# A change to a kernel

A Trainium2 kernel in raw Bass. Each change is traced through the code before it is run; then its result is given, and at the end why.

## The kernel

This version passes the check below. Parts that the changes do not touch are left out, as marked.

~~~python
from contextlib import ExitStack
import concourse.bass as bass
from concourse import mybir
P = 128
BANK = 512
ALU = mybir.AluOpType
ACT = mybir.ActivationFunctionType
AX = mybir.AxisListType
F32 = mybir.dt.float32
F16 = mybir.dt.float16
BF16 = mybir.dt.bfloat16
I32 = mybir.dt.int32
# ... lines 13 to 18 left out
H_SCALE = 8.0
ADJ_SCALE = 256.0
SUP_SCALE = 64.0
class Tile:
    def __init__(self, half, odd):
        self.half, self.odd = half, odd
        self.n = half * 2 + odd
        self.fixed = isinstance(half, int)
    def __add__(self, k):
        return Tile(self.half + (self.odd + k) // 2, (self.odd + k) % 2)
    def within(self, a, b):
        return not self.fixed or a <= self.n < b
def fixed(n):
    return Tile(n // 2, n % 2)
def over_tiles(eng, step, first, loop, tail, end):
    for n in range(first, loop):
        step(fixed(n))
    if tail > loop:
        with eng.Fori(loop // 2, tail // 2) as i:
            step(Tile(i, 0))
            step(Tile(i, 1))
    for n in range(tail, end):
        step(fixed(n))
def wait(eng, sem, count):
    if not isinstance(count, int) or count > 0:
        eng.wait_ge(sem, count)
# ... lines 45 to 55 stand in the diff
    LAST = N - (T - 1) * P
    assert D == BANK and T % 2 == 0 and T >= 12 and 96 < LAST < P
    with ExitStack() as ctx:
        def sb(name, shape, dt):
            return ctx.enter_context(nc.sbuf_tensor(name, shape, dt))
        NP = T * P
        mem = {
            "x1": sb("x1", [P, T, D], F32),
            "sup": sb("sup", [P, T * D], F32),
            "work": sb("work", [P, 4 * NP], F32),
            "ident": sb("ident", [P, P], F32),
# ... lines 67 to 97 stand in the diff
        def sem(name):
            return ctx.enter_context(nc.semaphore(name))
        x1, ident, ones, bias = mem["x1"], mem["ident"], mem["ones"], mem["bias"]
        rstd, nmr, rows_out, h, flag = mem["rstd"], mem["nmr"], mem["rows_out"], mem["h"], mem["flag"]
        sup = [mem["sup"][:, k * T * D // 2:(k + 1) * T * D // 2].bitcast(F16)
               .rearrange("p (t d) -> p t d", d=D) for k in range(2)]
        sup_hi, sup_lo = sup
        work = mem["work"]
        adj_raw = [work[:, k * NP:(k + 1) * NP] for k in range(2)]
# ... lines 107 to 114 stand in the diff
        hT_lo = mem["hT"][:, 2 * D:4 * D].rearrange("p (k d) -> p k d", k=2)
        bn6 = sb("bn6", [P, 2, 6], F32)
        mv = sb("mv", [P, 2, 2], F32)
        ve = sb("ve", [P, 2], F32)
# ... lines 119 to 132 stand in the diff
        blank = sem("blank")
        ident_done = sem("ident_done")
        ones_done = sem("ones_done")
        w_hi_done = sem("w_hi_done")
        w_lo_done = sem("w_lo_done")
        linked = sem("linked")
        var_done = sem("var_done")
        root_done = sem("root_done")
        stat_done = sem("stat_done")
        h_done = sem("h_done")
        hT_done = sem("hT_done")
        hhi_done = sem("hhi_done")
        hlo_done = sem("hlo_done")
        sup_done = sem("sup_done")
# ... lines 147 to 155 stand in the diff
        h2_done = sem("h2_done")
        rows_done = sem("rows_done")
        row_ones = sem("row_ones")
# ... lines 159 to 171 stand in the diff
            load_x(fixed(0))
            load_x(fixed(1))
            sp.dma_start(w_raw, w0.rearrange("(c p) n -> p c n", p=P)).then_inc(w_in, 16)
# ... lines 175 to 198 stand in the diff
        @block.gpsimd
        def _(pool):
            nc.gpsimd.memset(ident[:], 0.0).then_inc(blank, 1)
            pool.wait_ge(blank, 1)
            nc.gpsimd.affine_select(out=ident[:], in_=ident[:], compare_op=ALU.not_equal, fill=1.0, base=0,
                                    pattern=[[-1, P]], channel_multiplier=1).then_inc(ident_done, 1)
            pool.wait_ge(bias_in, 16)
            def add_bias(t):
                pool.wait_ge(h_done, t.n + 1)
                nc.gpsimd.tensor_tensor(x1[:, t.n, :], x1[:, t.n, :], bias[:], ALU.add).then_inc(bias_added, 1)
            def add_rows(t):
# ... lines 210 to 215 stand in the diff
        def _(act):
            def root(n, count):
                act.wait_ge(var_done, count)
                nc.scalar.activation(sd[:, 0:n], ve[:, 0:n], ACT.Sqrt).then_inc(root_done, 1)
            def normalize(t):
                act.wait_ge(stat_done, t.half + 1)
                wait(act, hT_done, t.n - 1)
                nc.scalar.activation(h[:, t.odd, :], x1[:, t.n, :], ACT.Relu, bias=nmr[:, bass.ds(t.n, 1)],
                                     scale=rstd[:, bass.ds(t.n, 1)]).then_inc(h_done, 1)
# ... lines 225 to 256 stand in the diff
                nc.scalar.activation(rows_out[:, t.odd, :], x1[:, t.n, :], ACT.Relu,
# ... lines 258 to 271 stand in the diff
        def _(dve):
            def link(ins, count):
                ins.then_inc(linked, 1)
                dve.wait_ge(linked, count)
            def hold():
                nc.vector.memset(held[:], 0.0)
            def statistics(first, n, base):
                hold()
                for k in range(n):
                    ins = nc.vector.bn_stats(bn6[:, k, :], x1[:, first.n + k, :])
                link(ins, base + 1)
                hold()
                for k in range(n):
                    ins = nc.vector.bn_aggr(mv[:, k, :], bn6[:, k, :])
                link(ins, base + 2)
                nc.vector.tensor_scalar(ve[:, 0:n], mv[:, 0:n, 1], EPS, None, ALU.add).then_inc(var_done, 1)
            def scales(first, n, base, count):
                dve.wait_ge(root_done, count)
                link(nc.vector.reciprocal(r0[:, 0:n], sd[:, 0:n]), base + 3)
                link(nc.vector.tensor_tensor(r1[:, 0:n], r0[:, 0:n], r0[:, 0:n], ALU.mult), base + 4)
                link(nc.vector.tensor_tensor(r1[:, 0:n], r1[:, 0:n], ve[:, 0:n], ALU.mult), base + 5)
                link(nc.vector.tensor_scalar(r1[:, 0:n], r1[:, 0:n], -0.5, 1.5, ALU.mult, ALU.add), base + 6)
                link(nc.vector.tensor_tensor(rstd[:, bass.ds(first.n, n)], r0[:, 0:n], r1[:, 0:n], ALU.mult),
                     base + 7)
                nc.vector.scalar_tensor_tensor(out=nmr[:, bass.ds(first.n, n)], in0=mv[:, 0:n, 0], scalar=-1.0,
                                               in1=rstd[:, bass.ds(first.n, n)], op0=ALU.mult,
                                               op1=ALU.mult).then_inc(stat_done, 1)
            LINKS = 7
            nc.vector.memset(x1[96:P, T - 1, :], 0.0)
            for k in range(2):
                ins = nc.vector.memset(adj_raw[k][:, N:NP], 0.0)
            ins.then_inc(padded, 1)
# ... lines 304 to 374 stand in the diff
        @block.tensor
        def _(pe):
            def transpose_h(t):
                pe.wait_ge(h_done, t.n + 1)
                wait(pe, hlo_done, t.n - 1)
                for c in range(C):
                    mm = nc.tensor.transpose(ps_hT[t.odd][:, c * P:(c + 1) * P], h[:, t.odd, c * P:(c + 1) * P],
                                             ident[:])
                mm.then_inc(hT_done, 1)
            def times_w(t):
                pe.wait_ge(hlo_done, t.n + 1)
# ... lines 386 to 417 stand in the diff
                if s.within(-1, T - 1):
                    transpose_h(s + 1)
                if s.fixed and s.n == 0:
# ... lines 421 to 442 stand in the diff
    NP = T * P
    LAST = N - (T - 1) * P
    DK = D // HEADS
    E = pairs.shape[0]
    EROWS = max(r for r in range(1, P + 1) if E % r == 0)
    ECOLS = E // EROWS
    COLS = [(c, min(BANK, NP - c)) for c in range(0, NP, BANK)]
    assert N * N < 1 << 24
    assert DK == 64
    with ExitStack() as ctx:
        def sb(name, shape, dt):
            return ctx.enter_context(nc.sbuf_tensor(name, shape, dt))
        def sem(name):
            return ctx.enter_context(nc.semaphore(name))
        x1, ident, ones = mem["x1"], mem["ident"], mem["ones"]
        rstd, nmr = mem["rstd"], mem["nmr"]
# ... lines 459 to 465 stand in the diff
        x1_tile = mem["h"][:, 1, :]
        h2T = mem["hT"][:, 0:2 * D].bitcast(F32)
        qT = mem["hT"][:, 2 * D:4 * D].bitcast(F32)
        wide = [x1[:].rearrange("p t d -> p (t d)")[:, k * NP:(k + 1) * NP] for k in range(4)]
        bias_of, scale_of, score, factor = wide
        off_diag = mem["bias"][:, 0:P]
        diag = mem["bias"][:, P:2 * P]
        meanT = mem["bias"][:, 2 * P:3 * P]
        bqT = sb("bqT", [P, C], F32)
        bkT = sb("bkT", [P, C], F32)
        pair_ids = sb("pair_ids", [EROWS, ECOLS, 2], I32)
        places = sb("places", [EROWS, ECOLS], U32)
        place = sb("place", [EROWS, 1], U32)
        held = sb("held_scatter", [P, 1], F32)
        top = sb("top", [P, 1], F32)
        minus_top = sb("minus_top", [P, 1], F32)
        total = sb("total", [P, 1], F32)
        share = sb("share", [P, 1], F32)
# ... lines 484 to 490 stand in the diff
        wT_done = sem("wT_done")
        wT_kept = sem("wT_kept")
        h2_made = sem("h2_made")
        h2_kept = sem("h2_kept")
        h2T_done = sem("h2T_done")
        h2T_kept = sem("h2T_kept")
# ... lines 497 to 508 left out
        qh_kept = sem("qh_kept")
# ... lines 510 to 515 left out
        exp_done = sem("exp_done")
        factor_done = sem("factor_done")
        meanT_done = sem("meanT_done")
        meanT_kept = sem("meanT_kept")
        mean_used = sem("mean_used")
# ... lines 521 to 526 stand in the diff
        def _(sp):
            sp.dma_start(pair_ids[:], pairs.rearrange("(p c) k -> p c k", p=EROWS)).then_inc(small_in, 16)
            for k in range(C):
                sp.dma_start(bqT[:, k:k + 1], bq.rearrange("(c p a) -> c p a", p=P, a=1)[k]).then_inc(small_in, 16)
                sp.dma_start(bkT[:, k:k + 1], bk.rearrange("(c p a) -> c p a", p=P, a=1)[k]).then_inc(small_in, 16)
            sp.dma_start(x1_dram[0:(T - 1) * P, :].rearrange("(t p) d -> p t d", p=P),
                         x1[:, 0:T - 1, :]).then_inc(x1_saved, 16)
            sp.dma_start(x1_dram[(T - 1) * P:N, :], x1[0:LAST, T - 1, :]).then_inc(x1_saved, 16)
            for n in range(2 * C):
                w = wk if n < C else wq
                wait(sp, wT_done, n)
                sp.dma_start(w_rows, w[(n % C) * P:(n % C + 1) * P, :]).then_inc(w_rows_in, 16)
            sp.wait_ge(wide_clear, 1)
            with sp.Fori(0, T - 1) as t:
                sp.dma_start(listed_rows[bass.ds(t * P, P), :], score[:, 0:N]).then_inc(zeros_stored, 16)
            sp.dma_start(listed_rows[(T - 1) * P:N, :], score[0:LAST, 0:N]).then_inc(zeros_stored, 16)
            sp.wait_ge(zeros_stored, 16 * T)
            sp.wait_ge(scattered, 16 * ECOLS)
            def tile(t, rows):
                wait(sp, result_done, t)
                for a, b in row_parts(rows):
                    at = bass.ds(t * P + a, b - a)
                    sp.dma_start(bias_of[a:b, 0:N], adj[at, :]).then_inc(tile_in, 16)
                    sp.dma_start(scale_of[a:b, 0:N], listed_rows[at, :]).then_inc(tile_in, 16)
                    sp.dma_start(x1_tile[a:b, :], x1_dram[at, :]).then_inc(tile_in, 16)
                sp.wait_ge(result_done, t + 1)
                for a, b in row_parts(rows):
                    sp.dma_start(out[bass.ds(t * P + a, b - a), :], result[a:b, :]).then_inc(result_stored, 16)
# ... lines 555 to 558 left out
            sp.wait_ge(result_stored, 16 * (T - 1 + len(row_parts(LAST))))
        @block.gpsimd
        def _(pool):
# ... lines 562 to 564 left out
            for block_, fill in ((off_diag, 0.0), (diag, SELF_SCORE)):
                ins = nc.gpsimd.affine_select(out=block_, in_=block_, compare_op=ALU.not_equal, fill=fill, base=0,
                                              pattern=[[-1, P]], channel_multiplier=1)
            ins.then_inc(diag_done, 1)
            pool.wait_ge(places_done, 1)
            pool.wait_ge(zeros_stored, 16 * T)
            def scatter(j):
                wait(pool, scattered, j * 16)
                nc.gpsimd.tensor_copy(place[:], places[:, bass.ds(j, 1)]).then_inc(place_done, 1)
                pool.wait_ge(place_done, j + 1)
                nc.gpsimd.tensor_tensor(held[:], ones[:], ones[:], ALU.mult)
                nc.gpsimd.indirect_dma_start(out=listed_dram, in_=ones[0:EROWS, :], in_offset=None,
                                             out_offset=bass.IndirectOffsetOnAxis(ap=place[:], axis=0)
# ... lines 578 to 583 left out
        def _(act):
            def make_h2(t):
                wait(act, h2T_done, t)
                wait(act, h2_kept, t)
                nc.scalar.activation(h2_tile, x1[:, t, :], ACT.Relu, bias=nmr[:, bass.ds(t, 1)],
                                     scale=rstd[:, bass.ds(t, 1)]).then_inc(h2_made, 1)
                act.wait_ge(h2_made, t + 1)
                nc.scalar.activation(h2[:, t, :], h2_tile, ACT.Copy).then_inc(h2_kept, 1)
# ... lines 592 to 594 left out
            def tile(t):
                act.wait_ge(qh_done, t)
                nc.scalar.activation(h2_tile, h2[:, t, :], ACT.Copy).then_inc(q_tile, 1)
                for head in range(HEADS):
                    act.wait_ge(top_done, t * HEADS + head + 1)
# ... lines 600 to 605 stand in the diff
        def _(dve):
            for n in range(2 * C):
# ... lines 608 to 621 stand in the diff
                                                  bkT[:, c:c + 1], None, ALU.add)
                ins.then_inc(k_kept, 1)
            keep_k(0)
            with dve.Fori(1, T) as t:
                keep_k(t)
            dve.wait_ge(x1_saved, 32)
            dve.wait_ge(h2_kept, T)
            nc.vector.memset(x1[:], 0.0).then_inc(wide_clear, 1)
# ... lines 630 to 632 left out
            def tile(t, loads):
                made = [0]
                def link(ins):
                    made[0] += 1
                    ins.then_inc(chain, 1)
# ... lines 638 to 644 stand in the diff
                    ins = nc.vector.tensor_scalar(qT[:, c * P:(c + 1) * P], ps_P[:, c * P:(c + 1) * P],
                                                  bqT[:, c:c + 1], None, ALU.add)
                ins.then_inc(q_kept, 1)
                dve.wait_ge(tile_in, loads)
                link(nc.vector.tensor_scalar(bias_of, bias_of, 1.0, None, ALU.is_equal))
                link(nc.vector.scalar_tensor_tensor(out=scale_of, in0=scale_of, scalar=float(DK) ** -0.5,
                                                    in1=bias_of, op0=ALU.mult, op1=ALU.mult))
                link(nc.vector.tensor_scalar(bias_of, bias_of, -1.0, MASKED, ALU.add, ALU.mult))
                here = bass.ds(t * P, P)
                nc.vector.tensor_tensor(scale_of[:, here], scale_of[:, here], off_diag, ALU.mult)
                link(nc.vector.tensor_tensor(bias_of[:, here], bias_of[:, here], off_diag, ALU.mult))
                link(nc.vector.tensor_tensor(bias_of[:, here], bias_of[:, here], diag, ALU.add))
# ... lines 657 to 663 stand in the diff
                    link(nc.vector.tensor_tensor(score, score, bias_of, ALU.add))
                    link(nc.vector.tensor_reduce(top[:], score, AX.X, ALU.max))
                    nc.vector.tensor_scalar(minus_top[:], top[:], -1.0, None, ALU.mult).then_inc(top_done, 1)
                    dve.wait_ge(exp_done, t * HEADS + head + 1)
                    link(nc.vector.reciprocal(share[:], total[:]))
                    link(nc.vector.tensor_scalar(share[:], share[:], 1.0 / HEADS, None, ALU.mult))
                    if head == 0:
                        ins = nc.vector.tensor_scalar(factor, score, share[:], None, ALU.mult)
                    else:
                        ins = nc.vector.scalar_tensor_tensor(out=factor, in0=score, scalar=share[:], in1=factor,
                                                             op0=ALU.mult, op1=ALU.add)
                    ins.then_inc(factor_done, 1)
                    dve.wait_ge(factor_done, t * HEADS + head + 1)
                for j in range(T):
                    dve.wait_ge(meanT_done, t * T + j + 1)
                    wait(dve, mean_used, t * T + j)
# ... lines 680 to 686 stand in the diff
            tile(T - 1, 16 * LOADS * (T - 1 + len(row_parts(LAST))))
        @block.tensor
        def _(pe):
            for n in range(2 * C):
                pe.wait_ge(w_rows_in, 16 * (n + 1))
                wait(pe, wT_kept, n)
                for c in range(C):
                    mm = nc.tensor.transpose(ps_T[:, c * P:(c + 1) * P], w_rows[:, c * P:(c + 1) * P], ident[:])
                mm.then_inc(wT_done, 1)
            pe.wait_ge(wT_kept, 2 * C)
            def transpose_h2(done):
                for c in range(C):
                    mm = nc.tensor.transpose(ps_T[:, c * P:(c + 1) * P], h2_tile[:, c * P:(c + 1) * P], ident[:])
                mm.then_inc(done, 1)
            def project(wT, done):
                for c in range(C):
                    for k in range(C):
                        mm = nc.tensor.matmul(ps_P[:, c * P:(c + 1) * P], wT[:, k, c * P:(c + 1) * P],
                                              h2T[:, k * P:(k + 1) * P], start=(k == 0), stop=(k == C - 1))
                mm.then_inc(done, 1)
            def keys(t):
                pe.wait_ge(h2_made, t + 1)
                wait(pe, h2T_kept, t)
                transpose_h2(h2T_done)
                pe.wait_ge(h2T_kept, t + 1)
                wait(pe, k_kept, t)
# ... lines 713 to 717 left out
            pe.wait_ge(h2_kept, T)
            def tile(t):
                pe.wait_ge(q_tile, t + 1)
                wait(pe, qh_kept, t)
                transpose_h2(qh_done)
                pe.wait_ge(qh_kept, t + 1)
                wait(pe, q_kept, t)
                project(wqT, q_done)
                pe.wait_ge(q_kept, t + 1)
                for head in range(HEADS):
# ... lines 728 to 734 stand in the diff
                    wait(pe, meanT_kept, t * T + j)
                    nc.tensor.transpose(ps_M[:, 0:P], factor[:, j * P:(j + 1) * P], ident[:]).then_inc(meanT_done, 1)
# ... lines 737 to 743 stand in the diff
                tile(t)
_INS = ['x', 'adj', 'L0_gnn_weight', 'L0_gnn_bias', 'L1_gnn_rel_pair_index', 'L1_gnn_Wq', 'L1_gnn_bq',
        'L1_gnn_Wk', 'L1_gnn_bk']
def kernel(**inputs):
    import numpy as _np
# ... lines 749 to 753 left out
    for name in _INS:
        a = _np.ascontiguousarray(inputs[name])
        arrays[f"in_{name}_dram"] = a
        args.append(nc.dram_tensor(f"in_{name}_dram", a.shape, _mybir.dt.from_np(a.dtype), kind="ExternalInput").ap())
    args.append(nc.dram_tensor("out_0_dram", inputs['x'].shape, _mybir.dt.float32, kind="ExternalOutput").ap())
# ... lines 759 to 761 left out
~~~

## The check

Each version is built for the chip and then run in the instruction-level simulator with its race detector on. The run must end, and the outputs must be finite and agree with the reference within bounds. A version can fail by a data race, a semaphore race, a deadlock, NaN or inf, wrong values, a read of memory that it has not written, or a refusal by the build. The simulator fills memory that was never written with NaN and refuses most reads of bytes that still belong to an earlier tile.

## Change 1, to the kernel above

~~~diff
--- before.py
+++ after.py
@@ -45,11 +45,6 @@
 def row_parts(rows):
     full = rows - rows % 16
     return [(a, b) for a, b in ((0, full), (full, rows)) if b > a]
-def groups_of(blocks):
-    n = -(-blocks // 4)
-    n += n % 2
-    sizes = [blocks // n + (k < blocks % n) for k in range(n)]
-    return [(sum(sizes[:k]), sizes[k]) for k in range(n)]
 def gnn_kernel(nc, x, adj, w0, b0, pairs, wq, bq, wk, bk, out):
     N, D = x.shape
     T = -(-N // P)
@@ -67,31 +62,28 @@
             "ones": sb("ones", [P, 1], F32),
             "rstd": sb("rstd", [P, T], F32),
             "nmr": sb("nmr", [P, T], F32),
-            "weights": sb("weights", [P, 8 * D], F32),
+            "halves": sb("halves", [P, NP], F32),
+            "weights": sb("weights", [P, 4 * D], F32),
             "rows_out": sb("rows_out", [P, 2, D], F32),
             "h": sb("h", [P, 2, D], F32),
             "hT": sb("hT", [P, 4 * D], F16),
             "bias": sb("bias", [P, D], F32),
             "flag": sb("flag", [1, 1], I32),
         }
-        banks = [ctx.enter_context(nc.psum_tensor(f"bank{k}", [P, BANK], F32)) for k in range(8)]
-        layer0_and_diagonal(nc, mem, banks, x, adj, w0, b0, out)
+        psum = ctx.enter_context(nc.psum_tensor("psum", [P, 8, BANK], F32))
+        layer0_and_diagonal(nc, mem, psum, x, adj, w0, b0, out)
         ones_found = nc.values_load(mem["flag"][0:1, 0:1], min_val=0, max_val=P * NP)
         with nc.If(ones_found > 0):
-            attention_layer(nc, mem, banks, adj, pairs, wq, bq, wk, bk, out)
-def layer0_and_diagonal(nc, mem, banks, x, adj, w0, b0, out):
+            attention_layer(nc, mem, psum, adj, pairs, wq, bq, wk, bk, out)
+def layer0_and_diagonal(nc, mem, psum, x, adj, w0, b0, out):
     N, D = x.shape
     C = D // P
     T = -(-N // P)
     NP = T * P
     LAST = N - (T - 1) * P
-    GROUPS = groups_of(T)
-    G = len(GROUPS)
-    FIRST, LOOP = -4, 2
-    TAIL = T - 6
-    EARLY = {}
-    for g in range(G):
-        EARLY.setdefault(TAIL + g * 6 // G, []).append(g)
+    HALVES = 2
+    S_STEPS = (-4, 2, T - 6, T + 1)
+    M_STEPS = (-1, 2, T - 4, T)
     with ExitStack() as ctx:
         def sb(name, shape, dt):
             return ctx.enter_context(nc.sbuf_tensor(name, shape, dt))
@@ -107,8 +99,10 @@
         at = [work[:, (2 + k) * NP:(3 + k) * NP].bitcast(F16) for k in range(2)]
         at_hi = [a[:, 0:NP] for a in at]
         at_lo = [a[:, NP:2 * NP] for a in at]
-        w_raw = mem["weights"][:, 0:C * D].rearrange("p (c d) -> p c d", c=C)
-        w_halves = mem["weights"][:, C * D:2 * C * D].bitcast(F16)
+        nat_hi, nat_lo = (mem["halves"][:, k * NP // 2:(k + 1) * NP // 2].bitcast(F16) for k in range(2))
+        w_raw = adj_raw[1][:, 0:C * D].rearrange("p (c d) -> p c d", c=C)
+        scaled0 = work[:, 3 * NP:4 * NP]
+        w_halves = mem["weights"][:].bitcast(F16)
         w_hi = w_halves[:, 0:C * D].rearrange("p (c d) -> p c d", c=C)
         w_lo = w_halves[:, C * D:2 * C * D].rearrange("p (c d) -> p c d", c=C)
         hT_hi = mem["hT"][:, 0:2 * D].rearrange("p (k d) -> p k d", k=2)
@@ -119,14 +113,16 @@
         sd = sb("sd", [P, 2], F32)
         r0 = sb("r0", [P, 2], F32)
         r1 = sb("r1", [P, 2], F32)
-        is_one = sb("is_one", [P, max(n for _, n in GROUPS) * P], BF16)
-        ones_seen = sb("ones_seen", [P, T * G], F32)
+        ones_seen = sb("ones_seen", [P, T * HALVES], F32)
         held = sb("held", [P, 1], F32)
         ones_of_row = sb("ones_of_row", [P, 1], F32)
-        ps_hT, ps_sup, ps_adj, ps_acc = banks[0:2], banks[2:4], banks[4:6], banks[6:8]
+        ps_hT, ps_sup, ps_acc = ([psum[:, b + k, :] for k in range(2)] for b in (0, 2, 4))
+        ps_flag = psum[0:1, 6, 0:1]
+        is_one = psum[:, 0:4, :].rearrange("p b n -> p (b n)")[:, 0:NP // HALVES]
         x_in = [sem(f"x_in{k}") for k in range(2)]
         adj_in = [sem(f"adj_in{k}") for k in range(2)]
         stored = [sem(f"stored{k}") for k in range(2)]
+        passed = sem("passed")
         w_in = sem("w_in")
         bias_in = sem("bias_in")
         padded = sem("padded")
@@ -147,9 +143,11 @@
         shi_done = sem("shi_done")
         slo_done = sem("slo_done")
         bias_added = sem("bias_added")
-        adjT_done = sem("adjT_done")
+        scaled0_done = sem("scaled0_done")
         ahi_done = sem("ahi_done")
         alo_done = sem("alo_done")
+        hiT_in = [sem(f"hiT_in{k}") for k in range(2)]
+        loT_in = [sem(f"loT_in{k}") for k in range(2)]
         counted = sem("counted")
         acc_done = sem("acc_done")
         x1_done = sem("x1_done")
@@ -159,13 +157,15 @@
         all_ones = sem("all_ones")
         flag_done = sem("flag_done")
         block = ctx.enter_context(nc.Block())
+        def last(t):
+            return t.fixed and t.n == T - 1
         def parts(t):
-            return row_parts(LAST if t.fixed and t.n == T - 1 else P)
+            return row_parts(LAST if last(t) else P)
         @block.sync
         def _(sp):
             def load_x(t):
                 wait(sp, x_in[t.odd], t.half * 16)
-                if t.fixed and t.n == T - 1:
+                if last(t):
                     sp.wait_ge(padded, 1)
                 for a, b in parts(t):
                     sp.dma_start(x1[a:b, t.n, :], x[bass.ds(t.n * P + a, b - a), :]).then_inc(x_in[t.odd], 16)
@@ -175,24 +175,35 @@
             sp.dma_start(bias[:], b0.rearrange("(a d) -> a d", a=1).broadcast_to([P, D])).then_inc(bias_in, 16)
             over_tiles(sp, load_x, 2, 2, T - 2, T)
             def load_adj(t):
-                wait(sp, adjT_done, (t.n - 1) * G)
-                wait(sp, counted, (t.n - 1) * G)
                 for a, b in parts(t):
                     sp.dma_start(adj_raw[t.odd][a:b, 0:N],
                                  adj[bass.ds(t.n * P + a, b - a), :]).then_inc(adj_in[t.odd], 16)
+            def transpose_adj(t):
+                wait(sp, acc_done, t.n - 1)
+                sp.sem_inc(passed, 1)
+                for made, halves, slots, landed in ((ahi_done, nat_hi, at_hi, hiT_in), (alo_done, nat_lo, at_lo, loT_in)):
+                    sp.wait_ge(made, t.n + 1)
+                    sp.sem_inc(passed, 1)
+                    sp.dma_start_transpose(slots[t.odd].rearrange("p (j i) -> p j i", i=P),
+                                           halves).then_inc(landed[t.odd], 16)
             def store(t):
                 sp.wait_ge(rows_done, t.n + 1)
                 for a, b in parts(t):
                     sp.dma_start(out[bass.ds(t.n * P + a, b - a), :],
                                  rows_out[a:b, t.odd, :]).then_inc(stored[t.odd], 16)
+            sp.wait_ge(padded, 1)
             load_adj(fixed(0))
+            sp.wait_ge(w_lo_done, 1)
             load_adj(fixed(1))
             def step(m):
-                if m.within(0, T - 2):
-                    load_adj(m + 2)
+                if m.within(-1, T - 1):
+                    transpose_adj(m + 1)
+                if m.within(-1, T - 3):
+                    sp.wait_ge(counted, (m.n + 2) * HALVES)
+                    load_adj(m + 3)
                 if m.within(1, T):
                     store(m + -1)
-            over_tiles(sp, step, 0, 2, T - 4, T)
+            over_tiles(sp, step, *M_STEPS)
             store(fixed(T - 1))
             sp.wait_ge(stored[0], 16 * (T // 2))
             sp.wait_ge(stored[1], 16 * (T // 2 - 1 + len(row_parts(LAST))))
@@ -210,6 +221,12 @@
                 pool.wait_ge(h2_done, t.n + 1)
                 nc.gpsimd.tensor_tensor(rows_out[:, t.odd, :], rows_out[:, t.odd, :], x1[:, t.n, :],
                                         ALU.add).then_inc(rows_done, 1)
+            pool.wait_ge(adj_in[0], 16)
+            nc.gpsimd.tensor_scalar(scaled0, adj_raw[0], ADJ_SCALE, None, ALU.mult).then_inc(scaled0_done, 1)
+            pool.wait_ge(scaled0_done, 1)
+            nc.gpsimd.tensor_copy(nat_hi, scaled0).then_inc(ahi_done, 1)
+            pool.wait_ge(ahi_done, 1)
+            nc.gpsimd.tensor_tensor(nat_lo, scaled0, nat_hi, ALU.subtract).then_inc(alo_done, 1)
             over_tiles(pool, add_bias, 0, 0, T, T)
             over_tiles(pool, add_rows, 0, 0, T, T)
         @block.scalar
@@ -225,32 +242,29 @@
             def h_high(t):
                 act.wait_ge(hT_done, t.n + 1)
                 wait(act, sup_done, t.n - 1)
-                nc.scalar.activation(hT_hi[:, t.odd, :], ps_hT[t.odd][:], ACT.Copy,
+                nc.scalar.activation(hT_hi[:, t.odd, :], ps_hT[t.odd], ACT.Copy,
                                      scale=H_SCALE).then_inc(hhi_done, 1)
             def sup_high(t):
                 act.wait_ge(sup_done, t.n + 1)
-                nc.scalar.activation(sup_hi[:, t.n, :], ps_sup[t.odd][:], ACT.Copy,
+                nc.scalar.activation(sup_hi[:, t.n, :], ps_sup[t.odd], ACT.Copy,
                                      scale=SUP_SCALE / (W_SCALE * H_SCALE)).then_inc(shi_done, 1)
-            def adj_high(t, g):
-                b, n = GROUPS[g]
-                act.wait_ge(adjT_done, t.n * G + g + 1)
-                nc.scalar.activation(at_hi[t.odd][:, b * P:(b + n) * P], ps_adj[g % 2][:, 0:n * P], ACT.Copy,
-                                     scale=ADJ_SCALE).then_inc(ahi_done, 1)
+            def adj_high(t):
+                act.wait_ge(adj_in[t.odd], 16 * (t.half + 1) if not last(t) else 16 * (t.half + len(parts(t))))
+                act.wait_ge(hiT_in[1 - t.odd], 16 * (t + 1).half)
+                nc.scalar.activation(nat_hi, adj_raw[t.odd], ACT.Copy, scale=ADJ_SCALE).then_inc(ahi_done, 1)
             def step(s):
-                if s.within(-2, T - 2):
-                    normalize(s + 2)
                 if s.within(-1, T - 1):
                     h_high(s + 1)
-                if s.within(0, T):
-                    sup_high(s)
+                if s.within(1, T + 1):
+                    sup_high(s + -1)
+                if s.within(-3, T - 3):
+                    normalize(s + 3)
                 if s.odd == 0 and s.within(-4, T - 4):
                     root(2, s.half + 3)
-                for g in EARLY.get(s.n, []) if s.fixed else []:
-                    adj_high(fixed(0), g)
-                if s.fixed and s.n == FIRST:
+                if s.fixed and s.n == -4:
                     act.wait_ge(w_in, 16)
                     nc.scalar.activation(w_hi, w_raw, ACT.Copy, scale=W_SCALE).then_inc(w_hi_done, 1)
-            over_tiles(act, step, FIRST, LOOP, TAIL, T)
+            over_tiles(act, step, *S_STEPS)
             def normalize_x1(t):
                 act.wait_ge(stat_done, T // 2 + t.n + 1)
                 wait(act, stored[t.odd], t.half * 16)
@@ -258,14 +272,12 @@
                                      bias=nmr[:, bass.ds(t.n, 1)],
                                      scale=rstd[:, bass.ds(t.n, 1)]).then_inc(h2_done, 1)
             def step2(m):
-                for g in range(G):
-                    if m.within(0, T - 1):
-                        adj_high(m + 1, g)
-                    if g == 1 and m.within(1, T):
-                        root(1, (m + -1).n + T // 2 + 1)
-                    if g == 3 and m.within(1, T):
-                        normalize_x1(m + -1)
-            over_tiles(act, step2, 0, 2, T - 2, T)
+                if m.within(1, T):
+                    root(1, (m + -1).n + T // 2 + 1)
+                    normalize_x1(m + -1)
+                if m.within(-1, T - 2):
+                    adj_high(m + 2)
+            over_tiles(act, step2, *M_STEPS)
             root(1, T + T // 2)
             normalize_x1(fixed(T - 1))
         @block.vector
@@ -304,71 +316,71 @@
             nc.vector.memset(ones[:], 1.0).then_inc(ones_done, 1)
             def h_low(t):
                 dve.wait_ge(hhi_done, t.n + 1)
-                nc.vector.scalar_tensor_tensor(out=hT_lo[:, t.odd, :], in0=ps_hT[t.odd][:], scalar=H_SCALE,
+                nc.vector.scalar_tensor_tensor(out=hT_lo[:, t.odd, :], in0=ps_hT[t.odd], scalar=H_SCALE,
                                                in1=hT_hi[:, t.odd, :], op0=ALU.mult,
                                                op1=ALU.subtract).then_inc(hlo_done, 1)
             def sup_low(t):
                 dve.wait_ge(shi_done, t.n + 1)
-                nc.vector.scalar_tensor_tensor(out=sup_lo[:, t.n, :], in0=ps_sup[t.odd][:],
+                nc.vector.scalar_tensor_tensor(out=sup_lo[:, t.n, :], in0=ps_sup[t.odd],
                                                scalar=SUP_SCALE / (W_SCALE * H_SCALE), in1=sup_hi[:, t.n, :],
                                                op0=ALU.mult, op1=ALU.subtract).then_inc(slo_done, 1)
-            def adj_low(t, g):
-                b, n = GROUPS[g]
-                dve.wait_ge(ahi_done, t.n * G + g + 1)
-                nc.vector.scalar_tensor_tensor(out=at_lo[t.odd][:, b * P:(b + n) * P], in0=ps_adj[g % 2][:, 0:n * P],
-                                               scalar=ADJ_SCALE, in1=at_hi[t.odd][:, b * P:(b + n) * P],
+            def adj_low(t):
+                dve.wait_ge(ahi_done, t.n + 1)
+                dve.wait_ge(loT_in[1 - t.odd], 16 * (t + 1).half)
+                nc.vector.scalar_tensor_tensor(out=nat_lo, in0=adj_raw[t.odd], scalar=ADJ_SCALE, in1=nat_hi,
                                                op0=ALU.mult, op1=ALU.subtract).then_inc(alo_done, 1)
-                wait(dve, counted, t.n * G + g)
-                nc.vector.tensor_scalar(is_one[:, 0:n * P], adj_raw[t.odd][:, b * P:(b + n) * P], 1.0, 0.0,
-                                        ALU.is_equal, ALU.add,
-                                        accum_out=ones_seen[:, bass.ds(t.n * G + g, 1)]).then_inc(counted, 1)
+            def count_ones(t):
+                for k in range(HALVES):
+                    wait(dve, counted, t.n * HALVES + k)
+                    nc.vector.tensor_scalar(is_one, adj_raw[t.odd][:, k * NP // 2:(k + 1) * NP // 2], 1.0, 0.0,
+                                            ALU.is_equal, ALU.add,
+                                            accum_out=ones_seen[:, bass.ds(t.n * HALVES + k, 1)]
+                                            ).then_inc(counted, 1)
             def step(s):
+                if s.within(-1, T - 1):
+                    h_low(s + 1)
+                if s.within(1, T + 1):
+                    sup_low(s + -1)
                 if s.odd == 0 and s.within(-4, T - 4):
                     pair = s + 4
                     dve.wait_ge(x_in[0], 16 * pair.half + 16)
                     dve.wait_ge(x_in[1], 16 * (pair.half + 1) if not (pair.fixed and pair.n == T - 2)
                                 else 16 * (pair.half + len(row_parts(LAST))))
                     statistics(pair, 2, pair.half * LINKS)
-                if s.within(-1, T - 1):
-                    h_low(s + 1)
-                if s.within(0, T):
-                    sup_low(s)
-                if s.odd == 1 and s.within(-3, T - 3):
-                    pair = s + 3
+                if s.odd == 0 and s.within(-4, T - 4):
                     scales(pair, 2, pair.half * LINKS, pair.half + 1)
-                for g in EARLY.get(s.n, []) if s.fixed else []:
-                    adj_low(fixed(0), g)
-                if s.fixed and s.n == FIRST:
+                if s.fixed and s.n == -4:
                     dve.wait_ge(w_hi_done, 1)
                     nc.vector.scalar_tensor_tensor(out=w_lo, in0=w_raw, scalar=W_SCALE, in1=w_hi, op0=ALU.mult,
                                                    op1=ALU.subtract).then_inc(w_lo_done, 1)
-            over_tiles(dve, step, FIRST, LOOP, TAIL, T)
+            over_tiles(dve, step, *S_STEPS)
             def links_before(t):
                 return (t.n + T // 2) * LINKS
             def finish(t):
                 dve.wait_ge(acc_done, t.n + 1)
-                nc.vector.scalar_tensor_tensor(out=x1[:, t.n, :], in0=ps_acc[t.odd][:],
+                nc.vector.scalar_tensor_tensor(out=x1[:, t.n, :], in0=ps_acc[t.odd],
                                                scalar=1.0 / (ADJ_SCALE * SUP_SCALE), in1=x1[:, t.n, :],
                                                op0=ALU.mult, op1=ALU.add).then_inc(x1_done, 1)
                 dve.wait_ge(x1_done, t.n + 1)
                 statistics(t, 1, links_before(t))
             dve.wait_ge(bias_added, T)
             def step2(m):
-                for g in range(G):
-                    if m.within(0, T - 1):
-                        adj_low(m + 1, g)
-                    if g == 0 and m.within(1, T):
-                        finish(m + -1)
-                    if g == 2 and m.within(1, T):
-                        t = m + -1
-                        scales(t, 1, links_before(t), t.n + T // 2 + 1)
+                if m.within(1, T):
+                    t = m + -1
+                    finish(t)
+                    scales(t, 1, links_before(t), t.n + T // 2 + 1)
+                if m.fixed and m.n == -1:
+                    count_ones(fixed(0))
+                if m.within(-1, T - 2):
+                    adj_low(m + 2)
+                    count_ones(m + 2)
                 if m.fixed and m.n == T - 2:
-                    dve.wait_ge(counted, T * G)
+                    dve.wait_ge(counted, T * HALVES)
                     nc.vector.tensor_reduce(ones_of_row[:], ones_seen[:], AX.X, ALU.add).then_inc(row_ones, 1)
                 if m.fixed and m.n == T - 1:
                     dve.wait_ge(all_ones, 1)
-                    nc.vector.tensor_copy(flag[0:1, 0:1], ps_adj[0][0:1, 0:1]).then_inc(flag_done, 1)
-            over_tiles(dve, step2, 0, 2, T - 2, T)
+                    nc.vector.tensor_copy(flag[0:1, 0:1], ps_flag).then_inc(flag_done, 1)
+            over_tiles(dve, step2, *M_STEPS)
             t = fixed(T - 1)
             finish(t)
             scales(t, 1, links_before(t), T + T // 2)
@@ -386,32 +398,22 @@
                 wait(pe, slo_done, t.n - 1)
                 for c in range(C):
                     hi, lo = (v[:, t.odd, c * P:(c + 1) * P] for v in (hT_hi, hT_lo))
-                    nc.tensor.matmul(ps_sup[t.odd][:], hi, w_hi[:, c, :], start=(c == 0), stop=False)
-                    nc.tensor.matmul(ps_sup[t.odd][:], hi, w_lo[:, c, :], start=False, stop=False)
-                    mm = nc.tensor.matmul(ps_sup[t.odd][:], lo, w_hi[:, c, :], start=False, stop=(c == C - 1))
+                    nc.tensor.matmul(ps_sup[t.odd], hi, w_hi[:, c, :], start=(c == 0), stop=False)
+                    nc.tensor.matmul(ps_sup[t.odd], hi, w_lo[:, c, :], start=False, stop=False)
+                    mm = nc.tensor.matmul(ps_sup[t.odd], lo, w_hi[:, c, :], start=False, stop=(c == C - 1))
                 mm.then_inc(sup_done, 1)
-            def transpose_adj(t, g):
-                b, n = GROUPS[g]
-                if g == 0:
-                    tiles = t.half + 1 if not (t.fixed and t.n == T - 1) else t.half + len(row_parts(LAST))
-                    pe.wait_ge(adj_in[t.odd], tiles * 16)
-                wait(pe, alo_done, t.n * G + g - 1)
-                for k in range(n):
-                    mm = nc.tensor.transpose(ps_adj[g % 2][:, k * P:(k + 1) * P],
-                                             adj_raw[t.odd][:, (b + k) * P:(b + k + 1) * P], ident[:])
-                mm.then_inc(adjT_done, 1)
-            def times_support(t, g):
-                b, n = GROUPS[g]
-                if g == 0:
-                    wait(pe, x1_done, t.n - 1)
-                pe.wait_ge(alo_done, t.n * G + g + 1)
-                for j in range(b, b + n):
-                    hi, lo = (v[t.odd][:, j * P:(j + 1) * P] for v in (at_hi, at_lo))
-                    nc.tensor.matmul(ps_acc[t.odd][:], hi, sup_hi[:, j, :], start=(j == 0), stop=False)
-                    nc.tensor.matmul(ps_acc[t.odd][:], hi, sup_lo[:, j, :], start=False, stop=False)
-                    mm = nc.tensor.matmul(ps_acc[t.odd][:], lo, sup_hi[:, j, :], start=False, stop=(j == T - 1))
-                if g == G - 1:
-                    mm.then_inc(acc_done, 1)
+            def times_support(t):
+                wait(pe, x1_done, t.n - 1)
+                pe.wait_ge(hiT_in[t.odd], 16 * (t.half + 1))
+                for j in range(T):
+                    hi = at_hi[t.odd][:, j * P:(j + 1) * P]
+                    nc.tensor.matmul(ps_acc[t.odd], hi, sup_hi[:, j, :], start=(j == 0), stop=False)
+                    nc.tensor.matmul(ps_acc[t.odd], hi, sup_lo[:, j, :], start=False, stop=False)
+                pe.wait_ge(loT_in[t.odd], 16 * (t.half + 1))
+                for j in range(T):
+                    lo = at_lo[t.odd][:, j * P:(j + 1) * P]
+                    mm = nc.tensor.matmul(ps_acc[t.odd], lo, sup_hi[:, j, :], start=False, stop=(j == T - 1))
+                mm.then_inc(acc_done, 1)
             pe.wait_ge(ident_done, 1)
             pe.wait_ge(padded, 1)
             def step(s):
@@ -421,22 +423,17 @@
                     pe.wait_ge(w_lo_done, 1)
                 if s.within(0, T):
                     times_w(s)
-                for g in EARLY.get(s.n, []) if s.fixed else []:
-                    transpose_adj(fixed(0), g)
-            over_tiles(pe, step, FIRST, LOOP, TAIL, T)
+            over_tiles(pe, step, *S_STEPS)
             pe.wait_ge(slo_done, T)
             def step2(m):
-                for g in range(G):
-                    if m.within(0, T - 1):
-                        transpose_adj(m + 1, g)
-                    times_support(m, g)
-                    if g == 0 and m.fixed and m.n == T - 1:
-                        pe.wait_ge(ones_done, 1)
-                        pe.wait_ge(row_ones, 1)
-                        nc.tensor.matmul(ps_adj[0][0:1, 0:1], ones_of_row[:], ones[:], start=True,
-                                         stop=True).then_inc(all_ones, 1)
-            over_tiles(pe, step2, 0, 2, T - 2, T)
-def attention_layer(nc, mem, banks, adj, pairs, wq, bq, wk, bk, out):
+                if m.within(0, T):
+                    times_support(m)
+                if m.fixed and m.n == T - 2:
+                    pe.wait_ge(ones_done, 1)
+                    pe.wait_ge(row_ones, 1)
+                    nc.tensor.matmul(ps_flag, ones_of_row[:], ones[:], start=True, stop=True).then_inc(all_ones, 1)
+            over_tiles(pe, step2, *M_STEPS)
+def attention_layer(nc, mem, psum, adj, pairs, wq, bq, wk, bk, out):
     N, D = out.shape
     C = D // P
     T = -(-N // P)
@@ -459,7 +456,7 @@
         h2 = mem["sup"][:].rearrange("p (t d) -> p t d", d=D)
         kT = mem["work"][:].rearrange("p (c n) -> p c n", c=C)
         wkT = mem["weights"][:, 0:C * D].rearrange("p (c d) -> p c d", c=C)
-        wqT = mem["weights"][:, C * D:2 * C * D].rearrange("p (c d) -> p c d", c=C)
+        wqT = mem["halves"][:, 0:C * D].rearrange("p (c d) -> p c d", c=C)
         w_rows = mem["rows_out"][:, 0, :]
         result = mem["rows_out"][:, 1, :]
         h2_tile = mem["h"][:, 0, :]
@@ -484,7 +481,8 @@
         x1_dram = nc.dram_tensor("x1_rows", [N, D], F32).ap()
         listed_dram = nc.dram_tensor("listed_pairs", [N * N, 1], F32).ap()
         listed_rows = listed_dram.rearrange("(r c) a -> r (c a)", c=N)
-        ps_T, ps_P, ps_S, ps_M, ps_O = banks[0], banks[1], banks[2:4], banks[4], banks[5]
+        ps_T, ps_P, ps_M, ps_O = (psum[:, b, :] for b in (0, 1, 4, 5))
+        ps_S = [psum[:, 2 + k, :] for k in range(2)]
         small_in = sem("small_in")
         x1_saved = sem("x1_saved")
         w_rows_in = sem("w_rows_in")
@@ -521,6 +519,8 @@
         product_done = sem("product_done")
         result_done = sem("result_done")
         result_stored = sem("result_stored")
+        def dots(head, k):
+            return ps_S[(head * len(COLS) + k) % 2]
         LOADS = 3
         block = ctx.enter_context(nc.Block())
         @block.sync
@@ -600,6 +600,7 @@
                     nc.scalar.activation(score[:, :], score[:, :], ACT.Exp, bias=minus_top[:], scale=1.0,
                                          accum_out=total[:]).then_inc(exp_done, 1)
             act.wait_ge(h2T_done, T)
+            act.wait_ge(h2_kept, T)
             with act.Fori(0, T) as t:
                 tile(t)
         @block.vector
@@ -608,14 +609,14 @@
                 dve.wait_ge(wT_done, n + 1)
                 wT, oc = (wkT, n) if n < C else (wqT, n - C)
                 nc.vector.tensor_copy(wT[:, :, oc * P:(oc + 1) * P],
-                                      ps_T[:].rearrange("p (c n) -> p c n", c=C)).then_inc(wT_kept, 1)
+                                      ps_T.rearrange("p (c n) -> p c n", c=C)).then_inc(wT_kept, 1)
             dve.wait_ge(small_in, 16 * (1 + 2 * C))
             nc.vector.scalar_tensor_tensor(out=places[:], in0=pair_ids[:, :, 0], scalar=float(N),
                                            in1=pair_ids[:, :, 1], op0=ALU.mult, op1=ALU.add).then_inc(places_done, 1)
             def keep_k(t):
                 dve.wait_ge(h2T_done, t + 1)
                 wait(dve, k_done, t)
-                nc.vector.tensor_copy(h2T, ps_T[:]).then_inc(h2T_kept, 1)
+                nc.vector.tensor_copy(h2T, ps_T).then_inc(h2T_kept, 1)
                 dve.wait_ge(k_done, t + 1)
                 for c in range(C):
                     ins = nc.vector.tensor_scalar(kT[:, c, bass.ds(t * P, P)], ps_P[:, c * P:(c + 1) * P],
@@ -638,7 +639,7 @@
                     dve.wait_ge(chain, t * LINKS + made[0])
                 dve.wait_ge(qh_done, t + 1)
                 wait(dve, q_done, t)
-                nc.vector.tensor_copy(h2T, ps_T[:]).then_inc(qh_kept, 1)
+                nc.vector.tensor_copy(h2T, ps_T).then_inc(qh_kept, 1)
                 dve.wait_ge(q_done, t + 1)
                 wait(dve, dots_done, t * HEADS * len(COLS))
                 for c in range(C):
@@ -657,7 +658,7 @@
                 for head in range(HEADS):
                     for k, (c, n) in enumerate(COLS):
                         dve.wait_ge(dots_done, (t * HEADS + head) * len(COLS) + k + 1)
-                        ins = nc.vector.tensor_tensor(score[:, c:c + n], ps_S[k % 2][:, 0:n], scale_of[:, c:c + n],
+                        ins = nc.vector.tensor_tensor(score[:, c:c + n], dots(head, k)[:, 0:n], scale_of[:, c:c + n],
                                                       ALU.mult)
                         ins.then_inc(dots_used, 1)
                     dve.wait_ge(dots_used, (t * HEADS + head + 1) * len(COLS))
@@ -680,7 +681,7 @@
                     nc.vector.tensor_copy(meanT, ps_M[:, 0:P]).then_inc(meanT_kept, 1)
                 dve.wait_ge(mean_used, (t + 1) * T)
                 wait(dve, result_stored, t * 16)
-                nc.vector.tensor_tensor(result, ps_O[:], x1_tile, ALU.add).then_inc(result_done, 1)
+                nc.vector.tensor_tensor(result, ps_O, x1_tile, ALU.add).then_inc(result_done, 1)
             tile(0, 16 * LOADS)
             with dve.Fori(1, T - 1) as t:
                 tile(t, (t + 1) * 16 * LOADS)
@@ -728,7 +729,7 @@
                     c, lanes = head * DK // P, slice(head * DK % P, head * DK % P + DK)
                     for k, (col, n) in enumerate(COLS):
                         wait(pe, dots_used, (t * HEADS + head) * len(COLS) + k - 1)
-                        nc.tensor.matmul(ps_S[k % 2][:, 0:n], qT[lanes, c * P:(c + 1) * P],
+                        nc.tensor.matmul(dots(head, k)[:, 0:n], qT[lanes, c * P:(c + 1) * P],
                                          kT[lanes, c, col:col + n], start=True, stop=True).then_inc(dots_done, 1)
                 pe.wait_ge(factor_done, (t + 1) * HEADS)
                 for j in range(T):
@@ -737,7 +738,7 @@
                     pe.wait_ge(meanT_kept, t * T + j + 1)
                     if j == 0:
                         wait(pe, result_done, t)
-                    mm = nc.tensor.matmul(ps_O[:], meanT, h2[:, j, :], start=(j == 0), stop=(j == T - 1))
+                    mm = nc.tensor.matmul(ps_O, meanT, h2[:, j, :], start=(j == 0), stop=(j == T - 1))
                     mm.then_inc(mean_used, 1)
             tile(0)
             with pe.Fori(1, T) as t:
~~~

### Trace

1. Hunks in order.
- `groups_of` goes.
- `weights` shrinks to 4·D. `halves` [P, NP] is added. PSUM becomes one `psum` [P, 8, BANK].
- `S_STEPS` and `M_STEPS` replace the loop constants.
- `w_raw` moves into `adj_raw[1]`. `nat_hi`/`nat_lo` lie in `halves`, and `scaled0` is `work[:, 3*NP:4*NP]`.
- `is_one` moves to PSUM banks 0-3, `ps_acc` to 4-5, `ps_flag` to 6.
- New semaphores are `passed`, `scaled0_done`, `hiT_in`, `loT_in`. `adjT_done` is gone.
- SP gains `transpose_adj`. Pool prepares tile 0.
- ACT `adj_high` and DVE `adj_low` work on untransposed whole tiles. `count_ones` is separate.
- PE `times_support` reads the DMA-transposed slots.
- Attention gets renamed banks, `wqT` in `halves`, a `dots` helper and an extra `h2_kept` wait.

2. Sizes. C·D is 2048 for D = 512, so `w_raw` and `wqT` need NP ≥ 2048, and `w_raw` stays clear of the padding N:NP if N ≥ 2048. `is_one` takes NP/2 columns of 2048, so T ≤ 32 fits. The change adds 512·T bytes per partition and removes 8192 plus the old `is_one`. T is not printed, so no total can be formed. PSUM is 8 banks of 2 KiB, exactly 16 KiB.

3. `w_raw` sharing `adj_raw[1]`. The weight DMA ends in `w_in`. ACT reads it for `w_hi`, then DVE for `w_lo`, which waits `w_hi_done`. SP has `sp.wait_ge(w_lo_done, 1)` before `load_adj(fixed(1))`, so both readers have finished before the overwrite.

4. S phase by hand. At s=-4, DVE runs statistics for pair 0, and `scales` waits `root_done` 1; ACT runs `root(2, 1)`, then `w_hi`. At s=-3, ACT normalizes tile 0. At s=-1, PE transposes tile 0 and ACT runs `h_high(0)`. At s=1, ACT does `h_high(2)`, `sup_high(0)` and `normalize(4)`, which needs `stat_done` 3, set by DVE at s=0. Middle trips repeat this. The last fixed trip s=T only runs `sup_high(T-1)` and `sup_low(T-1)`. Every wait looks back to an earlier or same-step producer, so no cycle appears.

5. `is_one` on banks 0-3. Does it collide with PE or ACT on `ps_hT`/`ps_sup`? DVE begins `count_ones(0)` after `sup_low(T-1)`, which waits `shi_done` T, itself after `sup_done` T. All PE writes and ACT reads of those banks are then over. The output is FP32, so the PSUM write dtype is legal. Successive writes wait `counted`.

6. `adj_raw` reuse. `load_adj(2)` at m=-1 waits `counted` 2, and SP has already waited `ahi_done` 1 and `alo_done` 1, so Pool's read of `adj_raw[0]` is complete. `load_adj(3)` at m=0 waits `counted` 4, set by `count_ones(1)`. DVE issues that after `adj_low(1)`, which waits `ahi_done` 2, so ACT's read is covered as well.

7. `scaled0` is the same memory as `at[1]`. Transposes into `at_hi[1]` come from `transpose_adj(1)`, after SP waited `alo_done` ≥ 1 in `transpose_adj(0)`. Could DVE supply that first increment? `adj_low(1)` waits `loT_in[0]` ≥ 16, which follows Pool's increment. Pool's last read of `scaled0` is therefore done.

8. `nat_hi` as a single buffer. Its readers are the hi transpose and the low-half subtraction. The next writer is `adj_high`, with these waits:
`act.wait_ge(adj_in[t.odd], ...)` and `act.wait_ge(hiT_in[1 - t.odd], 16 * (t + 1).half)`.
The second covers the DMA reader. What covers the subtraction?

Take t=1 at m=-1. Pool runs `tensor_tensor(nat_lo, scaled0, nat_hi, ALU.subtract).then_inc(alo_done, 1)` after `ahi_done` 1. SP issues the hi transpose on that same `ahi_done` 1, before it reaches its `alo_done` wait. ACT's `adj_high(1)` needs `hiT_in[0]` ≥ 16 and `adj_in[1]` ≥ 16; the latter was issued after `w_lo_done`. Neither follows `alo_done` 1. ACT's S-phase waits concern `var_done`, `stat_done`, `hT_done`, `sup_done` and `w_in`, and none of them has Pool's subtraction behind it. DVE waits `bias_added` T, but only after its own S phase, and ACT at m=-1 waits on nothing DVE makes later. The Pool read and the ACT write of `nat_hi` are unordered.

9. Take t=2 at m=0. DVE `adj_low(1)` reads `in1=nat_hi` after `ahi_done` 2. ACT `adj_high(2)` needs `hiT_in[1]` ≥ 16, raised by the hi transpose of tile 1, which also starts on `ahi_done` 2. It also needs `adj_in[0]` ≥ 32, from `load_adj(2)`, gated by `counted` 2, which is `count_ones(0)`. DVE issues that before `adj_low(1)`. At m=0, `m.within(1, T)` is false, so no `root` wait intervenes. Again nothing orders the DVE read before the ACT write.

10. A middle trip, m=4. ACT calls `root(1, 3+T//2+1)`, waiting for the `var_done` of `finish(3)`, which DVE issues in step 4, after `adj_low(5)` of step 3. The DVE queue is strict FIFO by the Trainium skill's PSUM page, so the steady state has an indirect order for `adj_high(6)`. The hole is confined to the first two `adj_high` calls.

11. `nat_lo` by contrast. `adj_low(t)` waits `loT_in[1 - t.odd]`, and the transpose is its only reader, so it closes.

12. PE side. `times_support(t)` waits `hiT_in` and `loT_in` of its slot. `transpose_adj(2)` waits `acc_done` 1 before overwriting slot 0. Both streams issue from SP, so the two-stream transpose hazard does not arise. `passed` has no waiter and orders no engine.

13. Tail. At m=T-2, DVE waits `counted` 2T; the last count, tile T-1, was made at m=T-3. It then raises `row_ones`, which PE awaits after `times_support(T-2)`. DVE waits `all_ones` at T-1. There is no cycle. Stale rows of the last `adj_raw` can only recount real ones, which leaves the > 0 test unchanged.

14. Attention. `dots(head, k)` alternates banks by the running count, consistently in PE and DVE. HEADS·len(COLS) is even when HEADS is even (D/64 = 8), matching the `- 1` wait. `act.wait_ge(h2_kept, T)` only adds order.

15. Weighing. The loops terminate and the values follow if timing is kind. The missing order on `nat_hi` against `alo_done`, first between Pool's subtraction and `adj_high(1)`, then between `adj_low(1)` and `adj_high(2)`, holds on every schedule as an absent dependency. A race detector should report it before any value is compared. Wrong values from the overwritten halves rank second, and a space refusal third. The forecast is a data race.

Verdict before the run: it fails with a data race (chance of passing: 20 in 100).

### Result

The version failed with a data race.

~~~text
RaceCondition: Single-core race (core 0)
WRITE(halves) without proper synchronization with prior op READ(halves) which is Pool instruction #10, but this WRITE is only synchronized with Pool instructions through #9.
Prior Instruction I-277 :  PL TensorTensor wait:S[ahi_done]>=1 out=[dt.float16@halves_set+3328:[[6656, 128], [1, 3328]]] in=[dt.float32@work_set+9984:[[13312, 128], [1, 3328]], dt.float16@halves_set:[[6656, 128], [1, 3328]]] op=AluOpType.subtract  update:S[alo_done]++1
Current Instruction I-501 : ACT Activation wait:S[hiT_in0]>=16 out=[dt.float16@halves_set:[[6656, 128], [1, 3328]]] in=[dt.float32@work_set+3328:[[13312, 128], [1, 3328]], 0, 256, 0] func=ActivationFunctionType.Copy  update:S[ahi_done]++1
~~~

## Trying a fix

Steps 8 and 9 found this fault. The message is step 8's pair: Pool's I-277, Pool instruction #10, reads `nat_hi` in `halves`, and ACT's I-501 overwrites it with order only through #9. Waiting in `adj_high` for `alo_done` of `t.n` covers both steps' readers.

~~~diff
--- before.py
+++ after.py
@@ -252,4 +252,5 @@
                 act.wait_ge(adj_in[t.odd], 16 * (t.half + 1) if not last(t) else 16 * (t.half + len(parts(t))))
                 act.wait_ge(hiT_in[1 - t.odd], 16 * (t + 1).half)
+                act.wait_ge(alo_done, t.n)
                 nc.scalar.activation(nat_hi, adj_raw[t.odd], ACT.Copy, scale=ADJ_SCALE).then_inc(ahi_done, 1)
             def step(s):
~~~

`alo_done` reaches t only when tile t-1 has been subtracted, by Pool for tile 0 and by DVE afterwards, so both readers precede the overwrite. DVE issues `adj_low(t-1)` one step before ACT needs it, and that needs only the earlier `ahi_done` and `loT_in`, so no cycle forms. The next `alo_done` increment follows the counted one. No memory is added. A later fault hidden behind this first race remains the main risk, but a pass is likely. Chance of passing: 83 in 100.

The patched version failed with a data race.

~~~text
RaceCondition: Single-core race (core 0)
WRITE(psum) without proper synchronization with prior op READ(psum) which is DVE instruction #225, but this WRITE is only synchronized with DVE instructions through #224.
Prior Instruction I-884 : DVE TensorScalarPtr wait:S[shi_done]>=25 out=[dt.float16@sup_set+25600:[[26624, 128], [1, 512]]] in=[dt.float32@psum_set+1024:[[4096, 128], [1, 512]], 0.125, dt.float16@sup_set+12288:[[26624, 128], [1, 512]]] op0=AluOpType.mult reverse0=False op1=AluOpType.subtract reverse1=False apply_transpose=False is_tensor_scalar_addr=False is_scalar_tensor_tensor=True is_tensor_tensor_scan=False negate_second_output=False  update:S[slo_done]++1
[cut]
~~~

### A second try, on top of the first

The first fault is gone; one it hid now shows. I-884, DVE #225, waits `shi_done` 25, so it is `sup_low(24)`, reading PSUM columns 1024 to 1535, `ps_sup[0]`. The message is cut before the current instruction. The only printed later write there is `count_ones(0)`: its `is_one`, moved into PSUM by the change, takes 3328/2 = 1664 columns from 0. Its first pass skips `wait(dve, counted, 0)`. DVE's best order comes from `shi_done` 26: `times_w(25)` waited `slo_done` 24, hence `sup_low(23)`, evidently #224. Step 5 covered PE and ACT, not DVE's own reads; `sup_low(25)`, columns 1536 to 2047, is open too. A repair has to wait for both reads' completion: `slo_done` T, once, before M begins.

~~~diff
--- before.py
+++ after.py
@@ -366,4 +366,5 @@
                 statistics(t, 1, links_before(t))
             dve.wait_ge(bias_added, T)
+            dve.wait_ge(slo_done, T)
             def step2(m):
                 if m.within(1, T):
~~~

`slo_done` reaches T only when `sup_low(T-1)` completes, and DVE's earlier reads of banks 0 to 3 complete before it, so the first `is_one` write is ordered after all of them. Later writes already wait on `counted`. Those increments come from DVE instructions issued before the wait, so no deadlock arises, and no memory is added. The remaining risk is a third fault in the M phase or the attention block, which the race detector may not have reached yet. Chance of passing: 80 in 100.

The patched version passed the check.

The pass confirms that both waits together leave no fault the check sees; the patched version was not run on a chip. They make the two orders whose absence was reported. The `slo_done` line was tested only on top of the first.

"The only printed later write there" is false: later `count_ones` passes and the attention's `dots` write those columns too. The later passes wait on `counted` and PE has waited for `slo_done` T, so the first pass is still the one left without order. "A repair has to wait" is too strict: an `is_one` kept off the `ps_sup` banks would need no such wait. "That needs only" omits `acc_done` and `root_done`, waited on earlier in DVE's queue.

## Why change 1 failed

The rule comes from the code and the first message: a buffer's next writer must be ordered after every reader. Before the change, `at_hi` had two slots, and PE's `transpose_adj` waited `alo_done` before raising the `adjT_done` that ACT awaited.

The second message, which is cut before it names the writer, gives the other rule when read with the code: the race detector wants a completion that covers the read even where the same engine writes next. `is_one` formerly lay in SBUF, apart from the `ps_sup` banks. No run shows that a chip would be harmed by this second fault: the read and the write are both DVE's, in one in-order queue, so the `slo_done` line may only satisfy the check.

A chip could be harmed by the first fault: the Trainium skill's overview says engines run in parallel and synchronize only through semaphores, so `nat_lo` could be formed against tile 1's high half (not run).

The trace in hindsight. Step 8 decided the first run. Recounted: `16 * (t + 1).half` is 16 for t=1 and for t=2, and `adj_in[0]` reaches 32 from `load_adj(2)`, gated by `counted` 2. From `adj_high(3)` on, `root` waits a `var_done` raised after `adj_low(t-1)`, so step 10's limit to two calls holds.

Step 9's second race is not shown by any run, since the first stopped before it; the patched version waits `alo_done` 2 there. The message gives 3328 columns, so T is 26, inside step 2's bound. Step 2's sum leaves out `ones_seen`, which also shrinks, from T*G to 2*T columns. Step 5 is incomplete: it examined PE and ACT on banks 0-3, but not DVE's own last `ps_sup` reads, one of which the second run reported.

To carry over. When one staging buffer feeds both a DMA and a compute read, check that its next writer is ordered after both completions, directly or through other waits. Trace the first trips separately, since an indirect order in the steady state may not yet exist there. When a scratch output moves onto memory in use, list the writing engine's own earlier reads as well.
